# Transformer blocks, cross-attention, rotary causal attention and a mixture of experts

A Trainium2 kernel in raw Bass, and a series of changes to it. Each change is traced through the code, then its result is given.

The kernel runs NBLK transformer blocks, then cross-attention over NG = 4 groups of 512 tokens, then rotary causal attention and a mixture of E = 31 experts. Each engine has its own program, and explicit semaphores with cumulative counts order them; `Fori` loops run most of the groups. In cross-attention a group has XU = 16 units: pe writes a unit's scores to banks 0 and 1 or 2 and 3, dve takes row maxima into `negmax`, and act writes the Exps to a four-slot P and their sums to `rsum`. pe then transposes P into banks 4 and 5, act and dve copy these to PT, and pe multiplies PT with VX into bank 6 or 7. Near the end of a group, `cross_inputs` and `cross_keys` reuse score banks for the next group's query, context and keys.

## The inputs

The reference program's inputs, by name, type and shape:

~~~text
x: float32 [8, 256, 128]
ctx_1024: float32 [8, 256, 128]
mask_BxSxS2_ik1: int32 [8, 256, 256]
L0_attn_Wq: float32 [4, 128, 128]
L0_attn_bq: float32 [4, 128]
L0_attn_Wk: float32 [4, 128, 128]
L0_attn_bk: float32 [4, 128]
L0_attn_Wv: float32 [4, 128, 128]
L0_attn_bv: float32 [4, 128]
L0_attn_Wo: float32 [4, 128, 128]
L0_attn_bo: float32 [4, 128]
L0_attn_ln1_s: float32 [4, 128]
L0_attn_ln1_b: float32 [4, 128]
L0_attn_W1: float32 [4, 128, 512]
L0_attn_b1: float32 [4, 512]
L0_attn_W2: float32 [4, 512, 128]
L0_attn_b2: float32 [4, 128]
L0_attn_ln2_s: float32 [4, 128]
L0_attn_ln2_b: float32 [4, 128]
L0_xattn_w_q: float32 [128, 128]
L0_xattn_b_q: float32 [128]
L0_xattn_w_k: float32 [128, 128]
L0_xattn_b_k: float32 [128]
L0_xattn_w_v: float32 [128, 128]
L0_xattn_b_v: float32 [128]
L0_xattn_w_o: float32 [128, 128]
L0_xattn_b_o: float32 [128]
L0_ffn_positions: int32 [128]
L0_ffn_theta: float32 [32]
L0_ffn_gamma1: float32 [128]
L0_ffn_gamma2: float32 [128]
L0_ffn_q_w: float32 [128, 1024]
L0_ffn_q_b: float32 [1024]
L0_ffn_k_w: float32 [128, 1024]
L0_ffn_k_b: float32 [1024]
L0_ffn_v_w: float32 [128, 1024]
L0_ffn_v_b: float32 [1024]
L0_ffn_o_w: float32 [1024, 128]
L0_ffn_o_b: float32 [128]
L0_ffn_router_w: float32 [128, 31]
L0_ffn_router_b: float32 [31]
L0_ffn_sh_w1: float32 [128, 128]
L0_ffn_sh_b1: float32 [128]
L0_ffn_sh_w2: float32 [128, 128]
L0_ffn_sh_b2: float32 [128]
L0_ffn_re_w1: float32 [31, 128, 128]
L0_ffn_re_b1: float32 [31, 128]
L0_ffn_re_w2: float32 [31, 128, 128]
L0_ffn_re_b2: float32 [31, 128]
~~~

## The kernel

This version passes the check below. Parts that the changes do not touch are left out, as marked.

~~~python
import concourse.bass as bass
from concourse import mybir
from contextlib import ExitStack
B, S, D = 8, 256, 128
NBLK = 4
FF = 512
FC = FF // 128
GT = 512
NG = B * S // GT
TPG = GT // 128
NT = B * S // 128
NROW = 9 + FC
BIAS = {"bq": 0, "bk": 1, "bv": 2, "bo": 3, "b2": 4, "ln1_s": 5, "ln1_b": 6, "ln2_s": 7, "ln2_b": 8, "b1": 9}
XH, XK = 16, 8
BIG = -2.0 ** 100
H, HD = 16, 64
HT = H // 2
HQ = H // 4
E = 31
INV_2PI = 0.15915494309189535
TWO_PI_PARTS = (6.28125, 0.0019350051879882812, 3.0199159819567e-07)
HALF_PI = 1.5707963267948966
PI_BELOW = 3.1415925
def program(nc, t, out):
    f32 = mybir.dt.float32
    bf16 = mybir.dt.bfloat16
    f32r = mybir.dt.float32r
    i32 = mybir.dt.int32
    ACT = mybir.ActivationFunctionType
    ALU = mybir.AluOpType
    ctx = ExitStack()
    with ctx:
        def sb(name, shape, dt=f32):
            return ctx.enter_context(nc.sbuf_tensor(name, shape, dt))
        AREA = 33 * 1024 + 512
# ... lines 36 to 55 left out
        def shared_r(name, shape):
            at = area_at + 4 * cursor[0]
            shared(shape)
            return nc.alloc_sbuf_tensor_at(name, shape, f32r, offset=at)
        def sem(name):
            return ctx.enter_context(nc.semaphore(name))
        psum = ctx.enter_context(nc.psum_tensor("psum", [128, 8, 512], f32))
        bank = [psum[:, i, :] for i in range(8)]
        ident = sb("ident", [128, 128])
        mhalf = sb("mhalf", [128, NT])
# ... lines 66 to 84 left out
        KV = sb("KV", [128, B])
# ... lines 86 to 110 left out
        QS = shared_r("QS", [128, 4, GT])
        KS = shared_r("KS", [128, 4, GT])
        negmax = sb("negmax", [128, 4, 2, 2])
        P = shared([128, 4, 2, 2, S])
        PT = shared([128, 2, 2, 512])
# ... lines 116 to 120 left out
        VX = shared([128, TPG, XH, 32], at=27 * 1024)
# ... lines 122 to 158 left out
        QR = shared([128, HT, GT])
        KR = shared([128, HT, GT])
# ... lines 161 to 175 left out
        top = shared([128, NT, 8])
        topi = shared([128, NT, 8], mybir.dt.uint32)
        topf = shared([128, NT, 8])
        expf = shared([128, E])
# ... lines 180 to 246 left out
        s_vx = sem("cross_v_ready")
        s_s = sem("cross_scores_done")
        s_nm = sem("cross_max_ready")
        s_e = sem("cross_exp_done")
        s_t = sem("cross_probs_transposed")
        s_pt = [sem(f"cross_probs_ready{r}") for r in range(2)]
# ... lines 253 to 310 left out
        CW = 19
        ORDER = [("qkv", 0), ("qkv", 1), ("z", 0), ("qkv", 2), ("z", 1), ("qkv", 3), ("z", 2), ("z", 3),
# ... lines 313 to 317 left out
        PARTS = ((0, 0, 1, 1), (0, 1, 0, 1))
        ACT_COPIES = (1, 3)
        XU = 16
        LNPOS = {("in1", g): g for g in range(4)} | {("in2", g): 4 + g for g in range(4)}
# ... lines 322 to 338 left out
            def block_weight(name, blk):
                w = t["L0_attn_" + name]
                return w[blk] if isinstance(blk, int) else w[bass.ds(blk, 1), :, :].rearrange("a p n -> (a p) n")
            def load_qkv(blk):
                for j, n in enumerate(("Wq", "Wk", "Wv")):
                    sp.dma_start(wqkvo[:, j, :], block_weight(n, blk)).then_inc(s_wqkv, 16)
            def load_o(blk):
                sp.dma_start(wqkvo[:, 3, :], block_weight("Wo", blk)).then_inc(s_wo, 16)
            def load_ff(blk):
                sp.dma_start(w1[:, :], block_weight("W1", blk)).then_inc(s_wff, 16)
                sp.dma_start(w2[:, :, :], block_weight("W2", blk).rearrange("(c p) n -> p c n", p=128)).then_inc(s_wff, 16)
            def load_cross(g):
                sp.dma_start(ctxk[:, :, :], ctxin[:, bass.ds(g * TPG, TPG), :]).then_inc(s_ctx, 16)
            def load_mask(g):
                sp.dma_start(maskI[:, :, :], mskin[:, bass.ds(g * TPG, TPG), :]).then_inc(s_msk, 16)
# ... lines 354 to 406 left out
            def expert(slot, used, w1_src, w2_src, b1_src):
                sp.wait_ge(m_y, used)
                sp.dma_start(we1[:, slot, :], w1_src).then_inc(m_w[slot], 16)
                sp.dma_start(we2[:, slot, :], w2_src).then_inc(m_w[slot], 16)
                sp.dma_start(b1s[:, slot:slot + 1], b1_src).then_inc(m_w[slot], 16)
# ... lines 412 to 451 left out
            def root(g, n, eps):
                pool.wait_ge(s_mv, n + 1)
                pool.tensor_tensor(ve[:, g, :], mv[:, g, :, 1], eps[:, 0:TPG], ALU.add).then_inc(s_ve, 1)
                pool.wait_ge(s_ve, n + 1)
                pool.tensor_tensor(rstd[:, g, :], ve[:, g, :], mhalf[:, 0:TPG], ALU.pow).then_inc(s_rs, 1)
# ... lines 457 to 490 left out
            def rms_root(k):
                pool.wait_ge(s_ss, NT * (k + 1))
                pool.tensor_tensor(ssm[:, k, :], ss[:, k, :], inv_d[:, :], ALU.mult).then_inc(s_rms, 1)
                pool.wait_ge(s_rms, 3 * k + 1)
                pool.tensor_tensor(sse[:, k, :], ssm[:, k, :], eps_o[:, :], ALU.add).then_inc(s_rms, 1)
                pool.wait_ge(s_rms, 3 * k + 2)
                pool.tensor_tensor(rms[:, k, :], sse[:, k, :], mhalf[:, :], ALU.pow).then_inc(s_rms, 1)
# ... lines 498 to 510 left out
        def _(act):
# ... lines 512 to 555 left out
                        for c in range(FC):
                            act.wait_ge(s_h, FC * n + c + 1)
                            act.activation(hT[:, g % 2, c, :], bank[(FC * g + c) % 3][:, :], ACT.Gelu_apprx_tanh,
                                           bias=bcur[:, 9 + c:10 + c]).then_inc(s_hg, 1)
                    if what == "ff2":
                        act.wait_ge(s_f, n + 1)
                        if g >= 2:
                            act.wait_ge(s_r, 8 * blk + NG + g - 1)
                        act.activation(fT[:, g % 2, :], bank[3][:, :], ACT.Gelu_apprx_tanh, bias=bcur[:, 4:5])\
                            .then_inc(s_fg, 1)
            for g in range(NG):
                act.wait_ge(s_tb, 8 * NBLK + g + 1)
                act.activation(xT[:, g, :], bank[6 + g % 2], ACT.Copy).then_inc(s_xr, 1)
            act.wait_ge(s_bqs, 1)
            def cross_q(g):
                act.wait_ge(s_xq, g + 1)
                act.activation(qfull[:, :], bank[0], ACT.Identity, bias=bqs[:, 0:1], scale=float(XK) ** -0.5).then_inc(s_qf, 1)
                act.wait_ge(s_qf, g + 1)
                act.activation(qparts[:, 0, :], qfull[:, :], ACT.Copy).then_inc(s_qh, 1)
            def cross_q_rows(g):
                for i in range(2):
                    act.wait_ge(s_qpl, 2 * g + i + 1)
                    act.activation(QS[:, 2 * i:2 * i + 2, :], psum[:, 2 * i:2 * i + 2, :], ACT.Copy).then_inc(s_qm, 1)
            def cross_attention(g, following):
                def keep(q):
                    act.wait_ge(s_pv, XU * g + 4 * q + 4)
                    act.activation(cnrm[:, :, q * 128:(q + 1) * 128], bank[6 + q % 2].rearrange("p (m n) -> p m n", m=4),
                                   ACT.Copy).then_inc(s_raw, 1)
                for u in range(XU + 2):
                    q, t4 = u // 4, u % 4
                    if u < XU:
                        if u >= 4:
                            act.wait_ge(s_t, 2 * (XU * g + u - 3))
                        for r in range(2):
                            act.wait_ge(s_nm, 2 * (XU * g + u) + r + 1)
                            for mm in range(2):
                                c = 4 * t4 + 2 * r + mm
                                last = act.activation(P[:, u % 4, r, mm, :], psum[:, 2 * (u % 2) + r, mm * S:(mm + 1) * S],
                                                      ACT.Exp, bias=negmax[:, u % 4, r, mm:mm + 1],
                                                      accum_out=rsum[:, q, c:c + 1])
                            last.then_inc(s_e, 1)
                    if u == XU - 1 and following is not None:
                        cross_q(following)
                    v = u - 2
                    if v >= 0 and v % 4 in ACT_COPIES:
                        if v >= 2:
                            act.wait_ge(s_pv, XU * g + v - 1)
                        act.wait_ge(s_t, 2 * (XU * g + v) + 2)
                        act.activation(PT[:, v % 2, 1, :], bank[5], ACT.Copy).then_inc(s_pt[1], 1)
                    if u % 4 == 2 and u > 4:
                        keep(u // 4 - 1)
                if following is not None:
                    cross_q_rows(following)
                keep(TPG - 1)
            cross_q(0)
            cross_q_rows(0)
            with act.Fori(0, NG - 1) as g:
                cross_attention(g, g + 1)
            cross_attention(NG - 1, None)
            for g in range(NG):
                act.wait_ge(s_xnt, g + 1)
                act.activation(xnT[:, g, :], bank[g % 2], ACT.Identity, scale=ccol[:, 0:1]).then_inc(s_xnT, 1)
            for k in range(2):
                act.wait_ge(s_ang, 7 * k + 7)
                act.activation(cs[:, 3 - k, :], rp[:, 0, k, S:2 * S], ACT.Sin).then_inc(s_tab, 1)
            act.wait_ge(s_tab, 2)
            for k in range(2):
                act.activation(cs[:, 1 - k, :], cs[:, 3 - k, :], ACT.Copy, scale=HD ** -0.5).then_inc(s_tab, 1)
            with act.Fori(0, NG) as g:
                def keep(q, th):
                    act.wait_ge(c_pv, XU * g + 4 * q + 2 * th + 2)
                    act.activation(cw[:, 4 * th:4 * th + 4, q * 128:(q + 1) * 128],
                                   bank[6 + th].rearrange("p (m n) -> p m n", m=4), ACT.Copy).then_inc(c_raw, 1)
                for u in range(XU):
# ... lines 630 to 634 left out
                    for r in range(2):
                        for mm in range(2):
                            h = 2 * (2 * tp + mm) + r
                            last = act.activation(Pc[:, u % 2, r, mm, 0:w], psum[:, 2 * (u % 2) + r, mm * w:(mm + 1) * w],
                                                  ACT.Exp, bias=negmax[:, u % 4, r, mm:mm + 1], accum_out=rsum[:, q, h:h + 1])
                    last.then_inc(c_e, 1)
                    if u % 2 == 1 and u > 1:
# ... lines 642 to 653 left out
            def gelu(e, e2, g, first):
                k = NG * e + g
                act.wait_ge(m_h, k + 1)
                if not first:
                    act.wait_ge(m_y, k - 1)
                act.activation(hE[:, g % 2, :], bank[g % 2], ACT.Gelu, bias=b1s[:, e2:e2 + 1]).then_inc(m_hg, 1)
# ... lines 660 to 670 left out
        def _(dve):
# ... lines 672 to 678 left out
            def norm(g, n):
                dve.wait_ge(s_tin, n + 1)
                src = bank[4 + g % 2]
                for i in range(TPG):
                    nc.vector.bn_stats(st[:, g, i, :], src[:, i * D:(i + 1) * D]).then_inc(s_st, 1)
                dve.wait_ge(s_st, TPG * n + TPG)
                nc.vector.memset(hold[:, :], 0.0)
                for i in range(TPG):
                    last = nc.vector.bn_aggr(mv[:, g, i, :], st[:, g, i, :])
                last.then_inc(s_mv, 1)
            def apply(g, n):
                dve.wait_ge(s_rs, n + 1)
                src = bank[4 + g % 2]
                for i in range(TPG):
                    last = nc.vector.tensor_scalar(ntok[:, g, i, :], src[:, i * D:(i + 1) * D], mv[:, g, i, 0:1],
                                                   rstd[:, g, i:i + 1], ALU.subtract, ALU.mult)
                last.then_inc(s_nt, 1)
# ... lines 696 to 758 left out
            def cross_mask(g):
                dve.wait_ge(s_msk, 16 * g + 16)
                nc.vector.tensor_scalar(maskb[:, :, :], maskI[:, :, :], 0, BIG, ALU.is_equal, ALU.mult).then_inc(s_mb, 1)
            def cross_context(g):
                dve.wait_ge(s_ct, g + 1)
                nc.vector.tensor_copy(cxT[:, :], bank[1]).then_inc(s_ctc, 1)
            def cross_k(g):
                dve.wait_ge(s_xk, g + 1)
                nc.vector.tensor_scalar(kfull[:, :], bank[2], xcol[:, 1:2], None, ALU.add).then_inc(s_kt, 1)
                dve.wait_ge(s_qh, g + 1)
                nc.vector.tensor_tensor(qparts[:, 1, :], qfull[:, :], qparts[:, 0, :].bitcast(f32), ALU.subtract).then_inc(s_ql, 1)
                dve.wait_ge(s_kt, g + 1)
                nc.vector.tensor_copy(kparts[:, 0, :], kfull[:, :]).then_inc(s_kh, 1)
                dve.wait_ge(s_kh, g + 1)
                nc.vector.tensor_tensor(kparts[:, 1, :], kfull[:, :], kparts[:, 0, :].bitcast(f32), ALU.subtract).then_inc(s_kl, 1)
            def cross_k_rows(g):
                for i in range(2):
                    dve.wait_ge(s_kpl, 2 * g + i + 1)
                    nc.vector.tensor_copy(KS[:, 2 * i:2 * i + 2, :], psum[:, 2 * i:2 * i + 2, :]).then_inc(s_ks, 1)
            def cross_v(g):
                dve.wait_ge(s_xv, g + 1)
                for k in range(TPG):
                    last = nc.vector.tensor_tensor(VX[:, k, :, 0:XK],
                                                   bank[5][:, k * D:(k + 1) * D].rearrange("p (h d) -> p h d", d=XK),
                                                   bvx[:, :].rearrange("p (h d) -> p h d", d=XK), ALU.add)
                last.then_inc(s_vx, 1)
            def cross_sum(g):
                dve.wait_ge(s_wo2, g + 1)
                gg = slice(g, g + 1) if isinstance(g, int) else bass.ds(g, 1)
                nc.vector.scalar_tensor_tensor(rT[:, gg, :].rearrange("p a n -> p (a n)"), bank[6], xcol[:, 2:3],
                                               xT[:, gg, :].rearrange("p a n -> p (a n)"),
                                               ALU.add, ALU.add).then_inc(s_r, 1)
            def cross_attention(g, following):
                def row_max(u):
                    for r in range(2):
                        dve.wait_ge(s_s, 2 * (XU * g + u) + r + 1)
                        nc.vector.tensor_reduce(out=negmax[:, u % 4, r, :],
                                                in_=bank[2 * (u % 2) + r].rearrange("p (m k) -> p m k", m=2),
                                                axis=mybir.AxisListType.X, op=ALU.max, negate=True).then_inc(s_nm, 1)
                row_max(0)
                row_max(1)
                for u in range(XU + 1):
                    if u < XU:
                        q, t4 = u // 4, u % 4
                        dve.wait_ge(s_e, 2 * (XU * g + u) + 2)
                        nc.vector.reciprocal(rinv[:, q, 4 * t4:4 * t4 + 4], rsum[:, q, 4 * t4:4 * t4 + 4]).then_inc(s_ri, 1)
                    if u + 2 < XU:
                        row_max(u + 2)
                    if u == XU - 1 and following is not None:
                        cross_mask(following)
                        cross_context(following)
                    if u:
                        v = u - 1
                        if v >= 2:
                            dve.wait_ge(s_pv, XU * g + v - 1)
                        for r in range(1 if v % 4 in ACT_COPIES else 2):
                            dve.wait_ge(s_t, 2 * (XU * g + v) + r + 1)
                            nc.vector.tensor_copy(PT[:, v % 2, r, :], bank[4 + r]).then_inc(s_pt[r], 1)
                if following is not None:
                    cross_k(following)
                    cross_k_rows(following)
                    cross_v(following)
                cross_sum(g)
            cross_mask(0)
            cross_context(0)
            cross_k(0)
            cross_k_rows(0)
            cross_v(0)
            with dve.Fori(0, NG - 1) as g:
                cross_attention(g, g + 1)
            cross_attention(NG - 1, None)
            for g in range(NG):
                norm(g, 8 * NBLK + NG + g)
                apply(g, 8 * NBLK + NG + g)
            dve.wait_ge(s_crT, 1)
            nc.vector.tensor_copy(ccol[:, :], bank[2][:, 0:2 + 4 * HQ]).then_inc(s_cc, 1)
# ... lines 835 to 839 left out
            def squares(k, src):
                for i in range(NT):
                    if NT * k + i >= 2:
                        dve.wait_ge(s_ss, NT * k + i - 1)
                    nc.vector.scalar_tensor_tensor(sq2[:, i % 2, :], src[:, i, :], 1.0, src[:, i, :], ALU.mult, ALU.mult,
                                                   accum_out=ss[:, k, i:i + 1]).then_inc(s_ss, 1)
            def scaled(k, src):
                dve.wait_ge(s_rms, 3 * k + 3)
                for i in range(NT):
                    last = nc.vector.tensor_scalar(xnr[:, i, :], src[:, i, :], rms[:, k, i:i + 1], None, ALU.mult)
                    if i % TPG == TPG - 1:
                        last.then_inc(s_xnr, 1)
# ... lines 852 to 856 left out
            for k in range(2):
# ... lines 858 to 873 left out
                dve.wait_ge(s_ang, 7 * k + 6)
                nc.vector.tensor_scalar(red, red, -PI_BELOW, PI_BELOW, ALU.max, ALU.min).then_inc(s_ang, 1)
            scaled(0, x2)
            dve.wait_ge(s_xnr, NG)
# ... lines 878 to 886 left out
            with dve.Fori(0, NG) as g:
# ... lines 888 to 910 left out
                def row_max(u):
                    w = 128 * (u // 4 % 2 + 1)
                    dve.wait_ge(c_s, XU * g + u + 1)
                    nc.vector.tensor_reduce(out=negmax[:, u % 4, :, :],
                                            in_=psum[:, 2 * (u % 2):2 * (u % 2) + 2, 0:2 * w].rearrange("p r (m k) -> p r m k", m=2),
                                            axis=mybir.AxisListType.X, op=ALU.max, negate=True).then_inc(c_nm, 1)
                row_max(0)
                row_max(1)
# ... lines 919 to 949 left out
            dve.wait_ge(m_st, 1)
            nc.vector.tensor_reduce(out=lmax[:, :], in_=lg[:, :, :], axis=mybir.AxisListType.X, op=ALU.max).then_inc(m_st, 1)
            dve.wait_ge(m_st, 2)
            nc.vector.tensor_tensor(lg[:, :, :], lg[:, :, :], lmax[:, :].unsqueeze(2).to_broadcast([128, NT, E]),
                                    ALU.subtract).then_inc(m_st, 1)
            nc.vector.tensor_copy(expf[:, :], expi[:, :]).then_inc(m_st, 1)
            dve.wait_ge(m_ex, 1)
            nc.vector.reduce_sum(lsum[:, :], lg[:, :, :], mybir.AxisListType.X).then_inc(m_st, 1)
            dve.wait_ge(m_st, 5)
            nc.vector.reciprocal(lrs[:, :], lsum[:, :]).then_inc(m_st, 1)
# ... lines 960 to 963 left out
            for i in range(NT):
                last = nc.vector.max(top[:, i, :], lg[:, i, :])
            last.then_inc(m_st, 1)
            dve.wait_ge(m_st, 8)
# ... lines 968 to 991 left out
            def add(e, g, first=False):
                k = NG * e + g
                if not first:
                    dve.wait_ge(m_a, k)
                dve.wait_ge(m_y, k + 1)
                for i in range(TPG):
                    n = g * TPG + i
                    last = nc.vector.scalar_tensor_tensor(res[:, n, :], bank[2 + g % 2][:, i * D:(i + 1) * D],
                                                          gate[:, n, bass.ds(e, 1)], res[:, n, :], ALU.mult, ALU.add)
                last.then_inc(m_a, 1)
# ... lines 1002 to 1028 left out
        def _(pe):
# ... lines 1030 to 1039 left out
            def to_tokens(g, n, free):
                pe.wait_ge(s_r, n + 1)
                if free is not None:
                    pe.wait_ge(s_nt, free)
                for i in range(TPG):
                    last = nc.tensor.transpose(bank[4 + g % 2][:, i * D:(i + 1) * D], rT[:, g, i * 128:(i + 1) * 128], ident[:, :])
                last.then_inc(s_tin, 1)
            def back(g, n, free_sem, free):
                pe.wait_ge(s_nt, n + 1)
                if free is not None:
                    pe.wait_ge(free_sem, free)
                for i in range(TPG):
                    last = nc.tensor.transpose(bank[6 + g % 2][:, i * 128:(i + 1) * 128], ntok[:, g, i, :], ident[:, :])
                last.then_inc(s_tb, 1)
            pe.wait_ge(s_bcol, 1)
            pe.wait_ge(s_x0, NG)
            with pe.Fori(0, NBLK) as blk:
                for what, g in ORDER:
                    n = NG * blk + g
                    if what == "qkv":
# ... lines 1060 to 1065 left out
                        for j in range(3):
                            last = nc.tensor.matmul(bank[3 * (g % 2) + j][:, :], wqkvo[:, j, :], xT[:, g, :], start=True, stop=True)
                        last.then_inc(s_qkv, 1)
                    if what == "o":
# ... lines 1070 to 1072 left out
                        if g >= 2:
                            pe.wait_ge(s_a1, n - 1)
                        nc.tensor.matmul(bank[6 + g % 2][:, :], wqkvo[:, 3, :], Vt[:, g, :], start=True, stop=True).then_inc(s_o, 1)
                    if what == "in1":
                        to_tokens(g, 8 * blk + g, 8 * blk + g - 1 if g >= 2 else None)
# ... lines 1078 to 1083 left out
                    if what == "ff1":
# ... lines 1085 to 1087 left out
                        for c in range(FC):
                            k = FC * g + c
                            if k >= 3:
                                pe.wait_ge(s_hg, FC * NG * blk + k - 2)
                            nc.tensor.matmul(bank[k % 3][:, :], w1[:, c * 128:(c + 1) * 128], x1T[:, g, :],
                                             start=True, stop=True).then_inc(s_h, 1)
                    if what == "ff2":
                        if g:
                            pe.wait_ge(s_fg, n)
                        for c in range(FC):
                            pe.wait_ge(s_hg, FC * n + c + 1)
                            last = nc.tensor.matmul(bank[3][:, :], w2[:, c, :], hT[:, g % 2, c, :], start=(c == 0), stop=(c == FC - 1))
                        last.then_inc(s_f, 1)
            for g in range(NG):
                to_tokens(g, 8 * NBLK + g, 8 * NBLK + g - 1 if g >= 2 else None)
            for g in range(NG):
                back(g, 8 * NBLK + g, s_xr, NG * NBLK + NG + g - 1 if g >= 2 else None)
            pe.wait_ge(s_wx, 16 * 8)
            for j in range(4):
                last = nc.tensor.transpose(bank[0][:, j * D:(j + 1) * D], wx[:, j, :], ident[:, :])
            last.then_inc(s_wxT, 1)
            nc.tensor.transpose(bank[1][:, 0:3], xrow[:, :], ident[0:3, 0:3]).then_inc(s_wxT, 1)
            pe.wait_ge(s_wpad, 1)
            for mp in range(4):
                last = nc.tensor.transpose(bank[2][:, mp * D:(mp + 1) * D], wxp[:, mp, :, :].rearrange("p j d -> p (j d)"), ident[:, :])
            last.then_inc(s_wxT, 1)
            pe.wait_ge(s_wxc, 3)
            pe.wait_ge(s_plc, 1)
            pe.wait_ge(s_ident, 3)
            pe.wait_ge(s_xr, NG * NBLK + 2 * NG)
            def cross_inputs(g, last_g):
                if last_g is not None:
                    pe.wait_ge(s_e, 2 * (XU * last_g + XU - 1))
                gg = slice(g, g + 1) if isinstance(g, int) else bass.ds(g, 1)
                nc.tensor.matmul(bank[0], wxT[:, 0, :], xT[:, gg, :].rearrange("p a n -> p (a n)"),
                                 start=True, stop=True).then_inc(s_xq, 1)
                pe.wait_ge(s_ctx, 16 * g + 16)
                for k in range(TPG):
                    last = nc.tensor.transpose(bank[1][:, k * D:(k + 1) * D], ctxk[:, k, :], ident[:, :])
                last.then_inc(s_ct, 1)
            def cross_keys(g, last_g):
                if last_g is not None:
                    pe.wait_ge(s_e, 2 * (XU * last_g + XU))
                pe.wait_ge(s_ctc, g + 1)
                nc.tensor.matmul(bank[2], wxT[:, 1, :], cxT[:, :], start=True, stop=True).then_inc(s_xk, 1)
            def placed(w, parts, done):
                for t4 in (2 * done, 2 * done + 1):
                    for part in range(2):
                        last = nc.tensor.matmul(bank[t4], place[:, w, part, t4 * 128:(t4 + 1) * 128], parts[:, part, :],
                                                start=(part == 0), stop=(part == 1))
                return last
            def cross_rows(g):
                pe.wait_ge(s_qh, g + 1)
                pe.wait_ge(s_ql, g + 1)
                for i in range(2):
                    placed(0, qparts, i).then_inc(s_qpl, 1)
                pe.wait_ge(s_kl, g + 1)
                for i in range(2):
                    pe.wait_ge(s_qm, 2 * g + i + 1)
                    placed(1, kparts, i).then_inc(s_kpl, 1)
            def cross_values(g, last_g):
                if last_g is not None:
                    pe.wait_ge(s_pt[1], XU * last_g + XU)
                for k in range(TPG):
                    last = nc.tensor.matmul(bank[5][:, k * D:(k + 1) * D], cxT[:, k * D:(k + 1) * D], wxT[:, 2, :],
                                            start=True, stop=True)
                last.then_inc(s_xv, 1)
            def cross_attention(g, following):
                def head(u, r, mm):
                    q, t4 = u // 4, u % 4
                    rows = slice(32 * (2 * r + mm), 32 * (2 * r + mm) + 32)
                    return nc.tensor.matmul(bank[2 * (u % 2) + r][:, mm * S:(mm + 1) * S],
                                            QS[rows, t4, q * 128:(q + 1) * 128], KS[rows, t4, q // 2 * S:q // 2 * S + S],
                                            start=False, stop=True, skip_group_check=True)
                def scores(u):
                    for r in range(2):
                        if u >= 2:
                            pe.wait_ge(s_e, 2 * (XU * g + u - 2) + r + 1)
                        nc.tensor.matmul(bank[2 * (u % 2) + r], identb[:, :],
                                         maskb[:, u // 4, :].unsqueeze(1).to_broadcast([128, 2, S]), start=True, stop=False,
                                         skip_group_check=True)
                        head(u, r, 0).then_inc(s_s0, 1)
                    for r in range(2):
                        pe.wait_ge(s_s0, 2 * (XU * g + u) + r + 1)
                        head(u, r, 1).then_inc(s_s, 1)
                def turn(u):
                    pe.wait_ge(s_pn, XU * g + u + 1)
                    for r in range(2):
                        if u:
                            pe.wait_ge(s_pt[r], XU * g + u)
                        elif r:
                            pe.wait_ge(s_vx, g + 1)
                        for mm in range(2):
                            for kt in range(2):
                                c = (2 * mm + kt) * 128
                                last = nc.tensor.transpose(bank[4 + r][:, c:c + 128], P[:, u % 4, r, mm, kt * 128:(kt + 1) * 128],
                                                           ident[:, :])
                        last.then_inc(s_t, 1)
                def values(u):
                    q, t4 = u // 4, u % 4
                    if u == 0:
                        pe.wait_ge(s_r, 8 * NBLK + NG + g)
                    if t4 == 0:
                        pe.wait_ge(s_raw, TPG * g + q - 1) if q >= 2 else None
                    for r in range(2):
                        pe.wait_ge(s_pt[r], XU * g + u + 1)
                    for kt in range(2):
                        for j in range(4):
                            c = (2 * (j % 2) + kt) * 128
                            last = nc.tensor.matmul(bank[6 + q % 2][32 * j:32 * j + 32, t4 * 128:(t4 + 1) * 128],
                                                    VX[:, 2 * (q // 2) + kt, 4 * t4 + j, :],
                                                    PT[:, u % 2, j // 2, c:c + 128], start=(kt == 0), stop=(kt == 1),
                                                    skip_group_check=True)
                    last.then_inc(s_pv, 1)
                pe.wait_ge(s_mb, g + 1)
                pe.wait_ge(s_qm, 2 * g + 2)
                pe.wait_ge(s_ks, 2 * g + 2)
                scores(0)
                scores(1)
                for u in range(XU + 2):
                    if u + 2 < XU:
                        scores(u + 2)
                    if 1 <= u <= XU:
                        turn(u - 1)
                    if u >= 2:
                        values(u - 2)
                    if following is not None:
                        if u == XU - 2:
                            cross_inputs(following, g)
                        if u == XU - 1:
                            cross_keys(following, g)
                if following is not None:
                    cross_rows(following)
                    cross_values(following, g)
                pe.wait_ge(s_raw, TPG * g + TPG)
                for mp in range(4):
                    last = nc.tensor.matmul(bank[6], woP[:, mp, :], cnrm[:, mp, :], start=(mp == 0), stop=(mp == 3))
                last.then_inc(s_wo2, 1)
            cross_inputs(0, None)
            cross_keys(0, None)
            cross_rows(0)
            cross_values(0, None)
            with pe.Fori(0, NG - 1) as g:
                cross_attention(g, g + 1)
            cross_attention(NG - 1, None)
            for g in range(NG):
                to_tokens(g, 8 * NBLK + NG + g, 8 * NBLK + NG + g - 1 if g >= 2 else None)
            pe.wait_ge(s_cw, 16 * CW)
            NC = 2
            nc.tensor.transpose(bank[2][:, 0:NC], crow[:, :], ident[0:NC, 0:NC])
            for half in range(2):
                last = nc.tensor.transpose(bank[2][:, NC + 2 * HQ * half:NC + 2 * HQ * (half + 1)],
                                           qbrow[:, :].rearrange("p (n h) -> p h n", h=2)[:, half, :], ident[0:2 * HQ, 0:2 * HQ])
            last.then_inc(s_crT, 1)
            xnr = rT[:, :, :].rearrange("p g (t d) -> p (g t) d", d=D)
            def turn_scaled(k):
                for g in range(NG):
                    pe.wait_ge(s_xnr, NG * k + g + 1)
                    if g >= 2:
                        pe.wait_ge(s_xnT, NG * k + g - 1)
                    for i in range(TPG):
                        last = nc.tensor.transpose(bank[g % 2][:, i * 128:(i + 1) * 128], xnr[:, g * TPG + i, :], ident[:, :])
                    last.then_inc(s_xnt, 1)
# ... lines 1251 to 1255 left out
            with pe.Fori(0, NG) as g:
                xg = xnT[:, bass.ds(g, 1), :].rearrange("p a n -> p (a n)")
                for k in range(2 * HQ):
# ... lines 1259 to 1262 left out
                    for half in range(2):
                        wt = qkw[:, w, hq * 4 * HD:(hq + 1) * 4 * HD].rearrange("p (n h) -> p h n", h=2)[:, half, :]
                        last = nc.tensor.matmul(bank[2 * (k % 2) + half], wt, xg, start=True, stop=True)
                    last.then_inc(s_qk, 1)
                pe.wait_ge(s_xg, g + 1)
                for k in range(2 * TPG):
                    if k >= 2:
                        pe.wait_ge(s_vc, 2 * TPG * g + k - 1)
                    nc.tensor.matmul(bank[4 + k % 2], xcur[:, k // 2 * 128:(k // 2 + 1) * 128], vw[:, k % 2 * 512:k % 2 * 512 + 512],
                                     start=True, stop=True).then_inc(s_cv, 1)
                for i in range(2):
                    pe.wait_ge(s_qr[i], 128 * (HQ * g + HQ))
                pe.wait_ge(s_rp, 2 * HQ * g + 2 * HQ)
                def scores(u):
                    q, tp = u // 4, u % 4
                    qt = q % 2
                    w = 128 * (qt + 1)
                    k0 = q // 2 * S
                    for r in range(2):
                        nc.tensor.matmul(bank[2 * (u % 2) + r][:, 0:2 * w], identb[:, :],
                                         maskc[:, qt, 0:w].unsqueeze(1).to_broadcast([128, 2, w]), start=True, stop=False,
                                         skip_group_check=True)
                    for mm in range(2):
                        for r in range(2):
                            rows = slice(64 * r, 64 * r + 64)
                            last = nc.tensor.matmul(bank[2 * (u % 2) + r][:, mm * w:(mm + 1) * w],
                                                    QR[rows, 2 * tp + mm, q * 128:(q + 1) * 128],
                                                    KR[rows, 2 * tp + mm, k0:k0 + w],
                                                    start=False, stop=True, skip_group_check=True)
                    last.then_inc(c_s, 1)
                def turn(u):
                    nk = u // 4 % 2 + 1
                    pe.wait_ge(c_e, XU * g + u + 1)
                    for r in range(2):
                        if u:
                            pe.wait_ge(c_pt, 2 * (XU * g + u) + r - 1)
                        for mm in range(2):
                            for kt in range(nk):
                                c = (nk * mm + kt) * 128
                                last = nc.tensor.transpose(bank[4 + r][:, c:c + 128], Pc[:, u % 2, r, mm, kt * 128:(kt + 1) * 128],
                                                           ident[:, :])
                        last.then_inc(c_t, 1)
                def values(u):
                    q, tp = u // 4, u % 4
                    nk = q % 2 + 1
                    if tp % 2 == 0 and q:
                        pe.wait_ge(c_raw, 2 * TPG * g + 2 * q + tp // 2 - 1)
                    pe.wait_ge(c_pt, 2 * (XU * g + u) + 2)
                    for mm in range(2):
                        tt = 2 * tp + mm
                        for kt in range(nk):
                            for r in range(2):
                                c = (nk * mm + kt) * 128
                                last = nc.tensor.matmul(bank[6 + tp // 2][64 * r:64 * r + 64, tt % 4 * 128:tt % 4 * 128 + 128],
                                                        Vc[:, 2 * (q // 2) + kt, (2 * tt + r) * HD:(2 * tt + r + 1) * HD],
                                                        PTc[:, u % 2, r, c:c + 128], start=(kt == 0), stop=(kt == nk - 1),
                                                        skip_group_check=True)
                    last.then_inc(c_pv, 1)
                scores(0)
                scores(1)
                pe.wait_ge(s_vc, 2 * TPG * g + 2 * TPG)
                for u in range(XU):
                    turn(u)
                    if u + 2 < XU:
                        scores(u + 2)
                    if u:
                        values(u - 1)
                values(XU - 1)
                pe.wait_ge(c_ri, g + 1)
                for q in range(TPG):
# ... lines 1333 to 1335 left out
                for tt in range(HT):
                    if tt >= 2:
                        pe.wait_ge(c_cn, HT * g + tt - 1)
                    nc.tensor.matmul(bank[2 + tt % 2], sel2[:, tt * 128:(tt + 1) * 128], rinvT[:, :], start=True, stop=True)\
                        .then_inc(c_rb, 1)
                pe.wait_ge(c_cn, HT * g + HT)
# ... lines 1342 to 1348 left out
            for i in range(NT):
                last = nc.tensor.matmul(bank[2][:, i * E:(i + 1) * E], anT[:, i // TPG, i % TPG * 128:(i % TPG + 1) * 128], rw[:, :],
                                        start=True, stop=True)
            last.then_inc(m_lg, 1)
            pe.wait_ge(m_st, 14)
# ... lines 1354 to 1357 left out
            for g in range(NG):
                pe.wait_ge(m_gc, g + 1)
                for i in range(TPG):
                    last = nc.tensor.matmul(bank[4 + g][:, i * D:(i + 1) * D], gT[:, (g * TPG + i) * 128:(g * TPG + i + 1) * 128],
                                            b2all[:, :], start=True, stop=True)
                last.then_inc(m_b2, 1)
            def hidden(e, slot, g, first):
                k = NG * e + g
                if not first:
                    pe.wait_ge(m_hg, k - 1)
                nc.tensor.matmul(bank[g % 2], we1[:, slot, :], anT[:, g, :], start=True, stop=True).then_inc(m_h, 1)
            def output(e, slot, g, first):
                k = NG * e + g
                pe.wait_ge(m_hg, k + 1)
                if not first:
                    pe.wait_ge(m_a, k - 1)
                for i in range(TPG):
                    last = nc.tensor.matmul(bank[2 + g % 2][:, i * D:(i + 1) * D], hE[:, g % 2, i * 128:(i + 1) * 128], we2[:, slot, :],
                                            start=True, stop=True)
                last.then_inc(m_y, 1)
            def pair(e0, loads, first):
                for slot in range(2):
                    e = e0 + slot
                    pe.wait_ge(m_w[slot], 48 * loads)
                    hidden(e, slot, 0, first and slot == 0)
                    for g in range(NG):
                        if g + 1 < NG:
                            hidden(e, slot, g + 1, first and slot == 0 and g == 0)
                        output(e, slot, g, first and slot == 0 and g < 2)
            pair(0, 1, True)
            with pe.Fori(1, (E - 1) // 2) as it:
                pair(2 * it, it + 1, False)
            pair(E - 1, (E + 1) // 2, False)
_OUT = (B, S, D)
def kernel(**inputs):
    import numpy as _np
    import concourse.bacc as _bacc
    from concourse import mybir as _mybir
    from concourse.bass_utils import run_bass_kernel_spmd as _run
    nc = _bacc.Bacc("TRN2", target_bir_lowering=False, num_devices=1)
    arrays, t = {}, {}
    for name, a in inputs.items():
        a = _np.ascontiguousarray(a)
        arrays["in_" + name] = a
        t[name] = nc.dram_tensor("in_" + name, a.shape, _mybir.dt.from_np(a.dtype), kind="ExternalInput").ap()
    o = nc.dram_tensor("out_0", _OUT, _mybir.dt.float32, kind="ExternalOutput").ap()
# ... lines 1404 to 1407 left out
~~~

## The check

Each version is built for the chip and then run in the instruction-level simulator with its race detector on. The run must end, and the outputs must be finite and agree with the reference within bounds. A version can fail by a data race (a PSUM bank conflict among them), a semaphore race, a deadlock, NaN or inf, wrong values, a read of memory that it has not written, or a refusal by the build. The simulator fills memory that was never written with NaN and refuses most reads of bytes that still belong to an earlier tile.

## Change 1, to the kernel above

~~~diff
--- before.py
+++ after.py
@@ -584,16 +584,16 @@
                 for u in range(XU + 2):
                     q, t4 = u // 4, u % 4
                     if u < XU:
+                        act.wait_ge(s_nm, XU * g + u + 1)
                         if u >= 4:
                             act.wait_ge(s_t, 2 * (XU * g + u - 3))
                         for r in range(2):
-                            act.wait_ge(s_nm, 2 * (XU * g + u) + r + 1)
                             for mm in range(2):
                                 c = 4 * t4 + 2 * r + mm
                                 last = act.activation(P[:, u % 4, r, mm, :], psum[:, 2 * (u % 2) + r, mm * S:(mm + 1) * S],
                                                       ACT.Exp, bias=negmax[:, u % 4, r, mm:mm + 1],
                                                       accum_out=rsum[:, q, c:c + 1])
-                            last.then_inc(s_e, 1)
+                        last.then_inc(s_e, 1)
                     if u == XU - 1 and following is not None:
                         cross_q(following)
                     v = u - 2
@@ -790,11 +790,10 @@
                                                ALU.add, ALU.add).then_inc(s_r, 1)
             def cross_attention(g, following):
                 def row_max(u):
-                    for r in range(2):
-                        dve.wait_ge(s_s, 2 * (XU * g + u) + r + 1)
-                        nc.vector.tensor_reduce(out=negmax[:, u % 4, r, :],
-                                                in_=bank[2 * (u % 2) + r].rearrange("p (m k) -> p m k", m=2),
-                                                axis=mybir.AxisListType.X, op=ALU.max, negate=True).then_inc(s_nm, 1)
+                    dve.wait_ge(s_s, XU * g + u + 1)
+                    nc.vector.tensor_reduce(out=negmax[:, u % 4, :, :],
+                                            in_=psum[:, 2 * (u % 2):2 * (u % 2) + 2, :].rearrange("p r (m k) -> p r m k", m=2),
+                                            axis=mybir.AxisListType.X, op=ALU.max, negate=True).then_inc(s_nm, 1)
                 row_max(0)
                 row_max(1)
                 for u in range(XU + 1):
@@ -1117,7 +1116,7 @@
             pe.wait_ge(s_xr, NG * NBLK + 2 * NG)
             def cross_inputs(g, last_g):
                 if last_g is not None:
-                    pe.wait_ge(s_e, 2 * (XU * last_g + XU - 1))
+                    pe.wait_ge(s_e, XU * last_g + XU - 1)
                 gg = slice(g, g + 1) if isinstance(g, int) else bass.ds(g, 1)
                 nc.tensor.matmul(bank[0], wxT[:, 0, :], xT[:, gg, :].rearrange("p a n -> p (a n)"),
                                  start=True, stop=True).then_inc(s_xq, 1)
@@ -1127,7 +1126,7 @@
                 last.then_inc(s_ct, 1)
             def cross_keys(g, last_g):
                 if last_g is not None:
-                    pe.wait_ge(s_e, 2 * (XU * last_g + XU))
+                    pe.wait_ge(s_e, XU * last_g + XU)
                 pe.wait_ge(s_ctc, g + 1)
                 nc.tensor.matmul(bank[2], wxT[:, 1, :], cxT[:, :], start=True, stop=True).then_inc(s_xk, 1)
             def placed(w, parts, done):
@@ -1159,17 +1158,17 @@
                     return nc.tensor.matmul(bank[2 * (u % 2) + r][:, mm * S:(mm + 1) * S],
                                             QS[rows, t4, q * 128:(q + 1) * 128], KS[rows, t4, q // 2 * S:q // 2 * S + S],
                                             start=False, stop=True, skip_group_check=True)
-                def scores(u):
+                def scores0(u):
                     for r in range(2):
-                        if u >= 2:
-                            pe.wait_ge(s_e, 2 * (XU * g + u - 2) + r + 1)
                         nc.tensor.matmul(bank[2 * (u % 2) + r], identb[:, :],
                                          maskb[:, u // 4, :].unsqueeze(1).to_broadcast([128, 2, S]), start=True, stop=False,
                                          skip_group_check=True)
                         head(u, r, 0).then_inc(s_s0, 1)
+                def scores1(u):
                     for r in range(2):
                         pe.wait_ge(s_s0, 2 * (XU * g + u) + r + 1)
-                        head(u, r, 1).then_inc(s_s, 1)
+                        last = head(u, r, 1)
+                    last.then_inc(s_s, 1)
                 def turn(u):
                     pe.wait_ge(s_pn, XU * g + u + 1)
                     for r in range(2):
@@ -1202,15 +1201,19 @@
                 pe.wait_ge(s_mb, g + 1)
                 pe.wait_ge(s_qm, 2 * g + 2)
                 pe.wait_ge(s_ks, 2 * g + 2)
-                scores(0)
-                scores(1)
+                for u in range(2):
+                    scores0(u)
+                    scores1(u)
                 for u in range(XU + 2):
                     if u + 2 < XU:
-                        scores(u + 2)
+                        pe.wait_ge(s_e, XU * g + u + 1)
+                        scores0(u + 2)
+                    if u >= 2:
+                        values(u - 2)
+                    if u + 2 < XU:
+                        scores1(u + 2)
                     if 1 <= u <= XU:
                         turn(u - 1)
-                    if u >= 2:
-                        values(u - 2)
                     if following is not None:
                         if u == XU - 2:
                             cross_inputs(following, g)
~~~

The change makes s_nm, s_s and s_e count once per unit in several places, merges the two row maxima, splits scores into scores0 and scores1, and moves values ahead of turn. Two things are to be checked: whether values(u - 2), issued before turn(u - 1), finds its PT halves already copied, and whether every wait on s_e in dve and pe asks for a count its increments reach.

In iteration u of pe, `values(u - 2)` waits for both `s_pt` at XU * g + u - 1, the copies of units through u - 2. Those copies follow turn(u - 2), issued one iteration earlier. dve makes its copies behind row_max(u + 1), whose scores1(u + 1) was issued in that iteration too. act's odd ones stand behind unit u's Exps, fed by scores1(u), and at u = 15 behind cross_q, fed by iteration 14. So values needs nothing from turn(u - 1), and this place holds.

act now adds to s_e once per unit. The three waits on pe ask for one count per unit, but dve still has `dve.wait_ge(s_e, 2 * (XU * g + u) + 2)`. In group 0, row_max(0) and row_max(1) bring s_nm to 2, and act's units 0 and 1 bring s_e to 2. dve at u = 0 passes, and row_max(2) makes s_nm 3. act's unit 2 makes s_e 3.

dve at u = 1 now asks for 4. The fourth count is unit 3's, where act waits at `act.wait_ge(s_nm, XU * g + u + 1)` for 4. That count is row_max(3)'s, which stands behind dve's own wait. The circle is closed.

Verdict: it deadlocks.

Result: the version deadlocked.

~~~text
DeadlockException: Deadlock detected!
simulate(): machine quiescent with 15 timeline(s) still parked — deadlock:
  Core 0: DVE waits for ACT, ACT waits for DVE.
  The program has branches, so an instruction said to be still to come may never run.
  Core 0: DVE is stuck at I-1976 (Reciprocal, kernel.py:803): cross_exp_done (Sem170) is 3 and must be >= 4. ACT I-891 (Activation, kernel.py:593) adds 1 on each pass of its loop, and ACT is stuck in that loop at I-909; 31 more instructions would add to it.
  Core 0: ACT is stuck at I-909 (Activation, kernel.py:593): cross_max_ready (Sem169) is 3 and must be >= 4. DVE I-1956 (TensorReduce, kernel.py:794) adds 1 on each pass of its loop, and DVE is stuck in that loop at I-1976; 31 more inst
~~~

## Change 2, to the kernel above

~~~diff
--- before.py
+++ after.py
@@ -593,7 +593,7 @@
                                 last = act.activation(P[:, u % 4, r, mm, :], psum[:, 2 * (u % 2) + r, mm * S:(mm + 1) * S],
                                                       ACT.Exp, bias=negmax[:, u % 4, r, mm:mm + 1],
                                                       accum_out=rsum[:, q, c:c + 1])
-                            last.then_inc(s_e, 1)
+                        last.then_inc(s_e, 1)
                     if u == XU - 1 and following is not None:
                         cross_q(following)
                     v = u - 2
~~~

The change moves the increment of s_e out of the loop over r, so act signals once per unit, after the last of its four Exp activations. Two things are to be checked: whether that one increment covers the reads of both score banks of the unit, and whether the waits on s_e in dve's cross_attention and in scores, cross_inputs and cross_keys ask for counts that are reached.

A unit's four Exps are two on bank 2 * (u % 2) for r = 0, then two on the next bank for r = 1. After the loops `last` is the r = 1, mm = 1 Exp. The Trainium skill's PSUM page makes ScalarE's queue strict FIFO, so an increment on the fourth Exp covers the reads of both banks.

s_e now rises by 1 per unit, while dve asks for 2 * (XU * g + u) + 2 and scores for 2 * (XU * g + u - 2) + r + 1. In group 0, row_max(0) and row_max(1) make s_nm 4, two per unit, and act's units 0 and 1 make s_e 2. That satisfies scores(2), which asks for 1 and 2, and dve at u = 0, which asks for 2. row_max(2) makes s_nm 6, and unit 2 makes s_e 3.

dve at u = 1 waits for s_e 4, which only unit 3 adds. act's unit 3 waits for s_nm 7, which is row_max(3)'s first count, and row_max(3) follows dve's wait. scores(3) also stops at r = 1, asking for 4. Nothing can advance.

Verdict: it deadlocks.

Result: the version deadlocked.

~~~text
DeadlockException: Deadlock detected!
simulate(): machine quiescent with 15 timeline(s) still parked — deadlock:
  Core 0: ACT waits for DVE, DVE waits for ACT.
  The program has branches, so an instruction said to be still to come may never run.
  Core 0: ACT is stuck at I-932 (Activation, kernel.py:593): cross_max_ready (Sem169) is 6 and must be >= 7. DVE I-2042 (TensorReduce, kernel.py:795) adds 1 on each pass of its loop, and DVE is stuck in that loop at I-2074; 63 more instructions would add to it.
  Core 0: DVE is stuck at I-2074 (Reciprocal, kernel.py:804): cross_exp_done (Sem170) is 3 and 
~~~

## Change 3, to the kernel above

~~~diff
--- before.py
+++ after.py
@@ -584,16 +584,16 @@
                 for u in range(XU + 2):
                     q, t4 = u // 4, u % 4
                     if u < XU:
+                        act.wait_ge(s_nm, XU * g + u + 1)
                         if u >= 4:
                             act.wait_ge(s_t, 2 * (XU * g + u - 3))
                         for r in range(2):
-                            act.wait_ge(s_nm, 2 * (XU * g + u) + r + 1)
                             for mm in range(2):
                                 c = 4 * t4 + 2 * r + mm
                                 last = act.activation(P[:, u % 4, r, mm, :], psum[:, 2 * (u % 2) + r, mm * S:(mm + 1) * S],
                                                       ACT.Exp, bias=negmax[:, u % 4, r, mm:mm + 1],
                                                       accum_out=rsum[:, q, c:c + 1])
-                            last.then_inc(s_e, 1)
+                        last.then_inc(s_e, 1)
                     if u == XU - 1 and following is not None:
                         cross_q(following)
                     v = u - 2
@@ -790,17 +790,16 @@
                                                ALU.add, ALU.add).then_inc(s_r, 1)
             def cross_attention(g, following):
                 def row_max(u):
-                    for r in range(2):
-                        dve.wait_ge(s_s, 2 * (XU * g + u) + r + 1)
-                        nc.vector.tensor_reduce(out=negmax[:, u % 4, r, :],
-                                                in_=bank[2 * (u % 2) + r].rearrange("p (m k) -> p m k", m=2),
-                                                axis=mybir.AxisListType.X, op=ALU.max, negate=True).then_inc(s_nm, 1)
+                    dve.wait_ge(s_s, XU * g + u + 1)
+                    nc.vector.tensor_reduce(out=negmax[:, u % 4, :, :],
+                                            in_=psum[:, 2 * (u % 2):2 * (u % 2) + 2, :].rearrange("p r (m k) -> p r m k", m=2),
+                                            axis=mybir.AxisListType.X, op=ALU.max, negate=True).then_inc(s_nm, 1)
                 row_max(0)
                 row_max(1)
                 for u in range(XU + 1):
                     if u < XU:
                         q, t4 = u // 4, u % 4
-                        dve.wait_ge(s_e, 2 * (XU * g + u) + 2)
+                        dve.wait_ge(s_e, XU * g + u + 1)
                         nc.vector.reciprocal(rinv[:, q, 4 * t4:4 * t4 + 4], rsum[:, q, 4 * t4:4 * t4 + 4]).then_inc(s_ri, 1)
                     if u + 2 < XU:
                         row_max(u + 2)
@@ -1117,7 +1116,7 @@
             pe.wait_ge(s_xr, NG * NBLK + 2 * NG)
             def cross_inputs(g, last_g):
                 if last_g is not None:
-                    pe.wait_ge(s_e, 2 * (XU * last_g + XU - 1))
+                    pe.wait_ge(s_e, XU * last_g + XU - 1)
                 gg = slice(g, g + 1) if isinstance(g, int) else bass.ds(g, 1)
                 nc.tensor.matmul(bank[0], wxT[:, 0, :], xT[:, gg, :].rearrange("p a n -> p (a n)"),
                                  start=True, stop=True).then_inc(s_xq, 1)
@@ -1127,7 +1126,7 @@
                 last.then_inc(s_ct, 1)
             def cross_keys(g, last_g):
                 if last_g is not None:
-                    pe.wait_ge(s_e, 2 * (XU * last_g + XU))
+                    pe.wait_ge(s_e, XU * last_g + XU)
                 pe.wait_ge(s_ctc, g + 1)
                 nc.tensor.matmul(bank[2], wxT[:, 1, :], cxT[:, :], start=True, stop=True).then_inc(s_xk, 1)
             def placed(w, parts, done):
@@ -1159,17 +1158,17 @@
                     return nc.tensor.matmul(bank[2 * (u % 2) + r][:, mm * S:(mm + 1) * S],
                                             QS[rows, t4, q * 128:(q + 1) * 128], KS[rows, t4, q // 2 * S:q // 2 * S + S],
                                             start=False, stop=True, skip_group_check=True)
-                def scores(u):
+                def scores0(u):
                     for r in range(2):
-                        if u >= 2:
-                            pe.wait_ge(s_e, 2 * (XU * g + u - 2) + r + 1)
                         nc.tensor.matmul(bank[2 * (u % 2) + r], identb[:, :],
                                          maskb[:, u // 4, :].unsqueeze(1).to_broadcast([128, 2, S]), start=True, stop=False,
                                          skip_group_check=True)
                         head(u, r, 0).then_inc(s_s0, 1)
+                def scores1(u):
                     for r in range(2):
                         pe.wait_ge(s_s0, 2 * (XU * g + u) + r + 1)
-                        head(u, r, 1).then_inc(s_s, 1)
+                        last = head(u, r, 1)
+                    last.then_inc(s_s, 1)
                 def turn(u):
                     pe.wait_ge(s_pn, XU * g + u + 1)
                     for r in range(2):
@@ -1202,15 +1201,19 @@
                 pe.wait_ge(s_mb, g + 1)
                 pe.wait_ge(s_qm, 2 * g + 2)
                 pe.wait_ge(s_ks, 2 * g + 2)
-                scores(0)
-                scores(1)
+                for u in range(2):
+                    scores0(u)
+                    scores1(u)
                 for u in range(XU + 2):
                     if u + 2 < XU:
-                        scores(u + 2)
+                        pe.wait_ge(s_e, XU * g + u + 1)
+                        scores0(u + 2)
+                    if u >= 2:
+                        values(u - 2)
+                    if u + 2 < XU:
+                        scores1(u + 2)
                     if 1 <= u <= XU:
                         turn(u - 1)
-                    if u >= 2:
-                        values(u - 2)
                     if following is not None:
                         if u == XU - 2:
                             cross_inputs(following, g)
~~~

The change makes s_nm, s_s and s_e count once per unit, takes both banks' row maxima in one reduction, splits scores into scores0 and scores1, and puts values before turn. Two things are to be checked: whether every wait on these three semaphores matches one increment per unit, and whether the new order on pe lets the other engines supply each s_pt, s_pn and s_e count pe waits for.

One `tensor_reduce` over both banks adds 1 to s_nm per unit, and act waits for XU * g + u + 1 before all four Exps. scores1 adds 1 to s_s on its last head; MATMULs complete in program order by the Trainium skill's TensorE page, so both banks are written when dve's equal count passes. act adds 1 to s_e on the fourth Exp of a strict FIFO queue. dve and the wait before scores0(u + 2) ask for XU * g + u + 1, cross_inputs for 16 * last_g + 15 (through unit 14) and cross_keys for 16 * last_g + 16. Every count is one per unit.

In pe's iteration u, values(u - 2) needs unit u - 2's copies. dve's stand behind row_max(u + 1) and turn(u - 2), both fed by iteration u - 1. act's odd ones stand behind unit u's Exps, fed by scores1(u) in iteration u - 2, and at u = 15 behind cross_q, fed by iteration 14. The s_e count for unit u rests on the same scores1(u), and turn(u - 1), whose s_pn producer is not printed, asks for unit u - 1 behind the same scores as before the change. Each is fed by work pe has already issued.

Verdict: it passes the check.

Result: the version passed the check.
